# A change to a kernel

A Trainium2 kernel in raw Bass. Each change is traced through the code before it is run; then its result is given, and at the end why.

## The inputs

The reference program's inputs, by name, type and shape:

~~~text
x: float32 [4, 512, 256]
fside_16xSxS_0: float32 [16, 512, 512]
cond_64: float32 [4, 64]
mask_BxS_bk0: bool [4, 512]
mask_BxS_bf1: bool [4, 512]
L0_cond_g_in: float32 [256]
L0_cond_null_attn_bias: float32 [16]
L0_cond_Wq: float32 [256, 1024]
L0_cond_Wkv: float32 [256, 128]
L0_cond_Wo: float32 [1024, 256]
L0_cond_g_out: float32 [256]
L0_ffn_weight: float32 [256, 256]
L1_cond_g_norm: float32 [256]
L1_cond_Wq: float32 [256, 1024]
L1_cond_Wkv: float32 [256, 128]
L1_cond_q_scale: float32 [64]
L1_cond_k_scale: float32 [64]
L1_cond_null_attn_bias: float32 [16]
L1_cond_w0: float32 [1, 256]
L1_cond_b0: float32 [256]
L1_cond_g0: float32 [256]
L1_cond_w1: float32 [256, 256]
L1_cond_b1: float32 [256]
L1_cond_g1: float32 [256]
L1_cond_w2: float32 [256, 16]
L1_cond_b2: float32 [16]
L1_cond_Wout: float32 [1024, 256]
L1_cond_g_out: float32 [256]
L1_ffn_w_router: float32 [256, 8]
L1_ffn_w1: float32 [8, 256, 1024]
L1_ffn_w2: float32 [8, 1024, 256]
L1_ffn_bias: float32 [1, 1, 256]
L2_cond_wt: float32 [8, 256]
L2_cond_wg: float32 [8, 64]
L2_cond_w_gate: float32 [8, 256, 128]
L2_cond_w_up: float32 [8, 256, 128]
L2_cond_w_down: float32 [8, 128, 256]
L2_cond_sw_gate: float32 [256, 256]
L2_cond_sw_up: float32 [256, 256]
L2_cond_sw_down: float32 [256, 256]
L2_ffn_Wr: float32 [256, 8]
L2_ffn_W1: float32 [8, 256, 1024]
L2_ffn_W2: float32 [8, 1024, 256]
L3_cond_g_norm: float32 [256]
L3_cond_Wq: float32 [256, 1024]
L3_cond_Wkv: float32 [256, 128]
L3_cond_q_scale: float32 [64]
L3_cond_k_scale: float32 [64]
L3_cond_null_attn_bias: float32 [16]
L3_cond_w0: float32 [1, 256]
L3_cond_b0: float32 [256]
L3_cond_g0: float32 [256]
L3_cond_w1: float32 [256, 256]
L3_cond_b1: float32 [256]
L3_cond_g1: float32 [256]
L3_cond_w2: float32 [256, 16]
L3_cond_b2: float32 [16]
L3_cond_Wout: float32 [1024, 256]
L3_cond_g_out: float32 [256]
L3_ffn_gate_w: float32 [8, 256]
L3_ffn_w1: float32 [8, 256, 512]
L3_ffn_w2: float32 [8, 512, 256]
L3_ffn_w3: float32 [8, 256, 512]
~~~

## The kernel

This version passes the check below. Parts that the changes do not touch are left out, as marked.

~~~python
from contextlib import ExitStack, contextmanager
import concourse.bass as bass
from concourse import mybir
F32 = mybir.dt.float32
BF16 = mybir.dt.bfloat16
I32 = mybir.dt.int32
U8 = mybir.dt.uint8
ALU = mybir.AluOpType
ACT = mybir.ActivationFunctionType
AX = mybir.AxisListType
ds = bass.ds
P = 128
B, S, D = 4, 512, 256
T = B * S
NT = T // P
QT = S // P
KD = D // P
H, DH = 16, 64
# ... lines 19 to 23 left out
class Memory:
# ... lines 25 to 36 left out
    def sb(self, name, shape, dt=F32):
        return self.stack.enter_context(self.nc.sbuf_tensor(f"{self.prefix}_{name}", shape, dt))
    def ps(self, name, shape, dt=F32):
        return self.stack.enter_context(self.nc.psum_tensor(f"{self.prefix}_{name}", shape, dt))
    def sem(self, name):
        self.semaphores.append(self.nc.alloc_semaphore(name=f"{self.prefix}_{name}"))
        return self.semaphores[-1]
    def start_at_one(self, *semaphores):
        for semaphore in semaphores:
            self.nc.gpsimd.sem_inc(semaphore, 1)
# ... lines 47 to 69 left out
def make_constants(nc, c, x):
    with ExitStack() as stack:
        m = Memory(nc, stack, "const")
        filled = m.sem("filled")
        done = m.sem("done")
# ... lines 75 to 79 left out
        def _(pool):
            pool.memset(c.ident[:], 0.0).then_inc(filled, 1)
            pool.memset(c.before[:], 1.0).then_inc(filled, 1)
            pool.memset(c.ones_b[:], 1.0).then_inc(done, 1)
# ... lines 84 to 86 left out
            pool.affine_select(out=c.ident[:], in_=c.ident[:], compare_op=ALU.not_equal, fill=1.0, base=0,
# ... lines 88 to 91 left out
def relative_bias(nc, c, layers):
    with ExitStack() as stack:
        m = Memory(nc, stack, "rel")
        J = range(len(layers))
# ... lines 96 to 100 left out
        hid, act, act_t = each("hid", [P, QT, D]), each("act", [P, QT, D]), each("act_t", [P, KD, S])
        stats, mv = each("stats", [P, QT, 6]), each("mv", [P, QT, 2])
        out_row = each("out_row", [H, REV])
        t_ps = [m.ps(f"t_ps{j}", [P, KD, S]) for j in J]
        h_ps = [m.ps(f"h_ps{j}", [P, QT, D]) for j in J]
        o_ps = [h_ps[j][0:H, 0:S // D, :].rearrange("p t d -> p (t d)") for j in J]
        loaded = [m.sem(f"loaded{j}") for j in J]
        rev_stored = [m.sem(f"rev_stored{j}") for j in J]
        names = "dist_made link mv_ready rooting rstd_ready pre_ready act_ready t_ready t_copied h_ready o_ready row_ready".split()
        (dist_made, link_s, mv_ready, rooting, rstd_ready, pre_ready, act_ready, t_ready, t_copied, h_ready, o_ready, row_ready) = (m.sem(x) for x in names)
# ... lines 111 to 126 left out
        def _(pool):
            pool.iota(dist_i[:], pattern=[[-P, QT]], base=S - 1, channel_multiplier=-1).then_inc(dist_made, 1)
# ... lines 129 to 133 left out
        def _(dve):
# ... lines 135 to 154 left out
            def copy_turned(n, j):
                dve.wait_ge(t_ready, N * n + j + 1)
                for k in range(KD):
                    nc.vector.tensor_copy(act_t[j][:, k, :], t_ps[j][:, k, :]).then_inc(t_copied, 1)
            dve.wait_ge(dist_made, 1)
            link(nc.vector.tensor_copy(dist[:], dist_i[:]))
            for j in J:
                nc.vector.memset(out_row[j][:, S:REV], NEG).then_inc(row_ready, 1)
# ... lines 163 to 183 left out
            for j in J:
                dve.wait_ge(o_ready, j + 1)
                nc.vector.tensor_scalar(out_row[j][:, 0:S], o_ps[j], b2[j][:, 0:1], None, ALU.add).then_inc(row_ready, 1)
# ... lines 187 to 195 left out
        def _(pe):
            for n in range(2):
                for j in J:
                    pe.wait_ge(act_ready, N * n + j + 1)
                    if n:
                        pe.wait_ge(t_copied, KD * (j + 1))
                    for k in range(KD):
                        for t in range(QT):
                            last = nc.tensor.transpose(t_ps[j][:, k, t * P:(t + 1) * P], act[j][:, t, k * P:(k + 1) * P], c.ident[:])
                    last.then_inc(t_ready, 1)
                for j in J:
                    pe.wait_ge(t_copied, KD * (N * n + j + 1))
# ... lines 208 to 214 left out
                    else:
                        for k in range(KD):
                            last = nc.tensor.matmul(o_ps[j], w2[j][:, k, :], act_t[j][:, k, :], start=(k == 0), stop=(k == KD - 1))
                        last.then_inc(o_ready, 1)
NULLS = 2 * DH + H
def attention_inputs(nc, c, l, w, cond, mask, stack, block):
# ... lines 221 to 224 left out
    wq = m.sb("wq", [P, KD, H * DH])
# ... lines 226 to 228 left out
    null_k, nsq, nn = m.sb("null_k", [P, DH]), m.sb("nsq", [P, DH]), m.sb("nn", [P, 1])
    qs, ks = m.sb("qs", [P, DH]), m.sb("ks", [P, DH])
    stats, mv = m.sb("stats", [P, B, QT, 6]), m.sb("mv", [P, B, QT, 2])
    xn = c.h
    kf, ksq, kn = m.sb("kf", [P, B, QT, DH]), m.sb("ksq", [P, QT, DH]), m.sb("kn", [P, B, QT])
    kdup = [m.sb(f"kdup{n}", [P, QT, 2, DH]) for n in range(2)]
    sq = [m.sb(f"sq{n}", [P, H, DH]) for n in range(2)]
    q_sb = [m.sb(f"q_sb{n}", [P, H, DH]) for n in range(4)] if cosine else None
    qn = m.sb("qn", [P, NT, H])
    x_ps = m.ps("x_ps", [P, KD, S])
    q_ps = [m.ps(f"q_ps{n}", [P, 2, S]) for n in range(2)]
    qt_ps = m.ps("qt_ps", [P, HP, P])
    names = "loaded cleared link xn_ready xt_ready xt_copied kv_ready kv_read kdup_ready kt_ready kt_copied wn_ready".split()
    (loaded, cleared, link_s, xn_ready, xt_ready, xt_copied, kv_ready, kv_read, kdup_ready, kt_ready, kt_copied, wn_ready) = (m.sem(s) for s in names)
    names = "mv_ready rooting rstd_ready null_summed null_floored null_root k_summed k_floored k_root q_summed q_floored q_root".split()
    (mv_ready, rooting, rstd_ready, null_summed, null_floored, null_root, k_summed, k_floored, k_root, q_summed, q_floored, q_root) = (m.sem(s) for s in names)
    names = "q_ready q_copied q_squared q_kept qt_ready qt_copied_a qt_copied_v nsn_scaled nsn_ready".split()
    (q_ready, q_copied, q_squared, q_kept, qt_ready, qt_copied_a, qt_copied_v, nsn_scaled, nsn_ready) = (m.sem(s) for s in names)
# ... lines 247 to 249 left out
    def _(sp):
# ... lines 251 to 255 left out
        sp.dma_start(wkv[:, :, 0:2 * DH], w["Wkv"].rearrange("(k p) n -> p k n", p=P)).then_inc(loaded, 16)
        sp.dma_start(wq[:], w["Wq"].rearrange("(k p) n -> p k n", p=P)).then_inc(loaded, 16)
        for n in range(2):
            sp.dma_start(mask_w[DH * n:DH * n + 1, :], mask.rearrange("b s -> (b s)").rearrange("(a n) -> a n", a=1)).then_inc(loaded, 16)
        sp.dma_start(null_bias[:], row(w["null_attn_bias"])).then_inc(loaded, 16)
    def nulls_of(b, n):
        return c.nsn[:, b, n, :]
    @block.gpsimd
    def _(pool):
        pool.memset(c.kmask[:], 0.0).then_inc(cleared, 1)
# ... lines 266 to 292 left out
    def _(dve):
# ... lines 294 to 298 left out
        def null_and_mask():
# ... lines 300 to 307 left out
            for n in range(2):
                at = slice(DH * n, DH * n + 1)
                link(nc.vector.tensor_scalar(c.kmask[at, :, :], mask_u[at, :].rearrange("a (b s) -> a b s", b=B), 1.0, -NEG,
# ... lines 311 to 314 left out
            flat = wq[:].rearrange("p k (h d) -> p (k h) d", d=DH)
            pair = null_k[:].unsqueeze(1).to_broadcast([P, H, DH])
            for k in range(KD):
                link(nc.vector.scalar_tensor_tensor(out=sq[k][:], in0=flat[:, H * k:H * (k + 1), :], scalar=-1.0 if cosine else -DH ** -0.5, in1=pair,
                                                    op0=ALU.mult, op1=ALU.mult))
                nc.vector.tensor_reduce(wkv[:, k, 2 * DH:], sq[k][:], AX.X, ALU.add).then_inc(wn_ready, 1)
# ... lines 321 to 339 left out
        def keys(b):
            dve.wait_ge(kv_read, 3 * (b + 1))
            if cosine:
                dve.wait_ge(k_root, b + 1)
                link(nc.vector.tensor_tensor(kf[:, b, :, :], kf[:, b, :, :], kn[:, b, :].unsqueeze(2).to_broadcast([P, QT, DH]), ALU.mult))
            if b >= 2:
                dve.wait_ge(kt_ready, b - 1)
            for n in range(2):
                if cosine:
                    nc.vector.tensor_tensor(kdup[b % 2][:, :, n, :], kf[:, b, :, :], ks[:].unsqueeze(1).to_broadcast([P, QT, DH]), ALU.mult).then_inc(kdup_ready, 1)
                else:
                    nc.vector.tensor_scalar(kdup[b % 2][:, :, n, :], kf[:, b, :, :], DH ** -0.5, None, ALU.mult).then_inc(kdup_ready, 1)
# ... lines 352 to 354 left out
        def keep_q(t):
            dve.wait_ge(q_copied, t + 1)
            dve.wait_ge(q_root, t + 1)
            nc.vector.tensor_tensor(q_sb[t % 4][:], q_sb[t % 4][:], qn[:, t, :].unsqueeze(2).to_broadcast([P, H, DH]), ALU.mult).then_inc(q_kept, 1)
        def take_qt(n):
            b, i = wide_q[n]
            dve.wait_ge(q_ready, n + 1)
            nc.vector.tensor_copy(c.qt[:, i, S * b:S * (b + 1)], q_ps[n // 2 % 2][:, n % 2, :]).then_inc(qt_copied_v, 1)
# ... lines 363 to 395 left out
    def _(a):
        def take_xt(b):
            a.wait_ge(xt_ready, b + 1)
            for k in range(KD):
                nc.scalar.activation(c.xt[:, k, S * b:S * (b + 1)], x_ps[:, k, :], ACT.Copy, scale=g[:, k:k + 1]).then_inc(xt_copied, 1)
        def take_kv(b):
            a.wait_ge(kv_ready, b + 1)
            kv = x_ps[:].rearrange("p k s -> p (k s)").rearrange("p (k s) -> p k s", k=KD)[:, :, 0:2 * NULLS].rearrange("p k (t n) -> p k t n", n=NULLS)
            nc.scalar.activation(kf[:, b, :, :].rearrange("p (k t) d -> p k t d", k=KD), kv[:, :, :, 0:DH], ACT.Copy).then_inc(kv_read, 1)
            nc.scalar.activation(c.v[:, QT * b:QT * (b + 1), :].rearrange("p (k t) d -> p k t d", k=KD), kv[:, :, :, DH:2 * DH], ACT.Copy).then_inc(kv_read, 1)
            nc.scalar.activation(c.nsn[:, b, :, :].rearrange("p (k t) d -> p k t d", k=KD), kv[:, :, :, 2 * DH:], ACT.Copy).then_inc(kv_read, 1)
        def take_kt(b):
            a.wait_ge(kt_ready, b + 1)
            nc.scalar.activation(c.kt[:, b, :], x_ps[:, 0, :], ACT.Copy).then_inc(kt_copied, 1)
        def take_q(t):
# ... lines 411 to 414 left out
            nc.scalar.activation(q_sb[t % 4][:].rearrange("p h d -> p (h d)"), flat, ACT.Copy).then_inc(q_copied, 1)
# ... lines 416 to 420 left out
        def turned_q(t):
            a.wait_ge(qt_ready, t + 1)
            nc.scalar.activation(c.qt[:, :, P * t:P * (t + 1)], qt_ps[:], ACT.Copy).then_inc(qt_copied_a, 1)
        def take_qt(n):
            b, i = wide_q[n]
            a.wait_ge(q_ready, n + 1)
            nc.scalar.activation(c.qt[:, i, S * b:S * (b + 1)], q_ps[n // 2 % 2][:, n % 2, :], ACT.Copy).then_inc(qt_copied_a, 1)
# ... lines 428 to 458 left out
    def _(pe):
        def turn_x(b):
# ... lines 461 to 463 left out
            for k in range(KD):
                for t in range(QT):
                    last = nc.tensor.transpose(x_ps[:, k, t * P:(t + 1) * P], xn[:, QT * b + t, k * P:(k + 1) * P], c.ident[:])
            last.then_inc(xt_ready, 1)
        def project_kv(b):
# ... lines 469 to 471 left out
            for t in range(QT):
                tok = slice(S * b + t * P, S * b + (t + 1) * P)
                for k in range(KD):
                    last = nc.tensor.matmul(x_ps[:, t // 2, NULLS * (t % 2):NULLS * (t % 2 + 1)], c.xt[:, k, tok], wkv[:, k, :], start=(k == 0), stop=(k == KD - 1))
            last.then_inc(kv_ready, 1)
        def turn_k(b):
            pe.wait_ge(kdup_ready, 2 * (b + 1))
            pe.wait_ge(kv_read, 3 * (b + 1))
            if b + 1 < B:
                pe.wait_ge(xt_copied, KD * (b + 2))
            for t in range(QT):
                last = nc.tensor.transpose(x_ps[:, 0, t * P:(t + 1) * P], kdup[b % 2][:, t, :, :].rearrange("p n d -> p (n d)"), c.ident[:])
            last.then_inc(kt_ready, 1)
        def project_q(t):
            if t >= 2:
                pe.wait_ge(q_copied, t - 1)
                pe.wait_ge(q_squared, t - 1)
            for n in range(2):
                for k in range(KD):
                    last = nc.tensor.matmul(q_ps[t % 2][:, n, :], c.xt[:, k, P * t:P * (t + 1)], wq[:, k, S * n:S * (n + 1)], start=(k == 0), stop=(k == KD - 1))
            last.then_inc(q_ready, 1)
        def turn_q(t):
            pe.wait_ge(q_kept, t + 1)
            if t:
                pe.wait_ge(qt_copied_a, t)
            for i in range(HP):
                last = nc.tensor.transpose(qt_ps[:, i, :], q_sb[t % 4][:, 2 * i:2 * i + 2, :].rearrange("p h d -> p (h d)"), c.ident[:])
            last.then_inc(qt_ready, 1)
        def project_qt(n):
            b, i = wide_q[n]
            if n >= 4:
                pe.wait_ge(qt_copied_v if n % 2 else qt_copied_a, n // 2 - 1)
            for k in range(KD):
                last = nc.tensor.matmul(q_ps[n // 2 % 2][:, n % 2, :], wq[:, k, P * i:P * (i + 1)], c.xt[:, k, S * b:S * (b + 1)], start=(k == 0), stop=(k == KD - 1))
            last.then_inc(q_ready, 1)
        pe.wait_ge(loaded, 16 * n_loads)
        turn_x(0)
        for b in range(B):
            pe.wait_ge(xt_copied, KD * (b + 1))
            if cosine:
                for j in range(QT):
                    t = QT * b + j
                    project_q(t)
                    if j == 0:
                        project_kv(b)
                    if j == 2 and b + 1 < B:
                        turn_x(b + 1)
                    if j == 3:
                        turn_k(b)
                    if t >= 2:
                        turn_q(t - 2)
            else:
                for i in range(HP):
                    project_qt(HP * b + i)
                    if i == 1:
                        project_kv(b)
                    if i == 4 and b + 1 < B:
                        turn_x(b + 1)
                    if i == 7:
                        turn_k(b)
        if cosine:
            for t in (NT - 2, NT - 1):
                turn_q(t)
def rounds(engine, n, one):
    one(0, True, False)
    with engine.Fori(1, n - 1) as i:
        one(i, False, False)
    one(n - 1, False, True)
def counted(engine, value):
    return value if isinstance(value, int) else engine.to_reg(value)
def attention(nc, c, l, bias_of, causal_select):
    cosine = l != 0
    ORDER = (0, 3, 1, 2)
# ... lines 545 to 551 stand in the diff
            bias = [[m.sb(f"bias{n}{hh}", [P, S]) for hh in range(2)] for n in range(2)]
# ... lines 553 to 580 stand in the diff
        def taken_by_vector(p):
            return steps[p][1] == 0 or p % 2 == 1
        @block.sync
        def _(sp):
            if cosine:
                sp.wait_ge(c.bands_stored, 32)
            for i in range(HP):
                if i >= 2:
                    sp.wait_ge(s_read, 2 * ROUND * (i - 1))
                if cosine:
                    for hh in range(2):
                        sp.dma_start(bias[i % 2][hh][:], bias_of(i, hh)).then_inc(bias_loaded[i % 2][0], 16)
                else:
                    for q in ORDER:
                        for hh in range(2):
                            sp.dma_start(bias[i % 2][hh][q][:], bias_of(i, hh, q)).then_inc(bias_loaded[i % 2][q], 16)
        @block.gpsimd
        def _(pool):
            def select(i, q):
                if causal_select:
                    pool.wait_ge(bias_loaded[i % 2][q], 32 * (i // 2 + 1))
                    for hh in range(2):
                        diag = bias[i % 2][hh][q][:, P * q:P * (q + 1)]
                        pool.affine_select(out=diag, in_=diag, compare_op=ALU.is_ge, fill=NEG, base=0,
                                           pattern=[[-1, P]], channel_multiplier=1).then_inc(bias_ready, 1)
            for q in ORDER[0:2]:
                select(0, q)
            for G in range(NG):
                if G + 2 < NG:
                    i, q, _ = steps[B * (G + 2)]
                    select(i, q)
                pool.wait_ge(s_read, 2 * B * (G + 1))
                pool.tensor_tensor(group_ap(c.p_null, G), group_ap(nmax, G), group_ap(c.nsn, G), ALU.subtract).then_inc(null_less, 1)
                pool.wait_ge(null_ready, G + 1)
                pool.wait_ge(p_ready, 2 * B * (G + 1))
# ... lines 616 to 622 stand in the diff
        @block.vector
        def _(dve):
            def largest(p):
                i, q, b = steps[p]
                n = P * (q + 1)
                if p % B == 0:
                    if causal_select:
                        dve.wait_ge(bias_ready, 2 * (p // B + 1))
                    elif p % ROUND == 0:
                        dve.wait_ge(bias_loaded[i % 2][0], 32 * (i // 2 + 1))
                for hh in range(2):
                    h = 2 * i + hh
# ... lines 635 to 666 stand in the diff
            def exponentials(p):
                i, q, b = steps[p]
                n = P * (q + 1)
# ... lines 670 to 700 stand in the diff
            def scores(p):
                i, q, b = steps[p]
                n = P * (q + 1)
# ... lines 704 to 742 stand in the diff
            scores(1)
# ... lines 744 to 755 stand in the diff
    g = m.sb("g", [P, D])
    null_v = m.sb("null_v", [P, 1])
    null_cols = m.sb("null_cols", [P, HP, H])
    null_w = m.sb("null_w", [H, D])
    pn_t = m.sb("pn_t", [H, 2, S])
    yn = m.sb("yn", [P, 2, QT, D])
    stats, mv = m.sb("stats", [P, QT, 6]), m.sb("mv", [P, QT, 2])
    y_ps = [m.ps(f"y_ps{n}", [P, QT, D]) for n in range(2)]
    two_banks = m.ps("two_banks", [P, KD, S])
    pn_ps, nw_ps = two_banks[:, 0, :], two_banks[:, 1, 0:D]
    loaded, cleared, cols_ready, nw_ready, nw_copied = (m.sem(x) for x in ("loaded", "cleared", "cols_ready", "nw_ready", "nw_copied"))
    pn_ready, pn_copied, y_ready, yn_ready, h_ready, link_s = (m.sem(x) for x in ("pn_ready", "pn_copied", "y_ready", "yn_ready", "h_ready", "link"))
    mv_ready, rooting, rstd_ready = m.sem("mv_ready"), m.sem("rooting"), m.sem("rstd_ready")
    @block.sync
    def _(sp):
        sp.dma_start(wo[:], w_out.rearrange("(c p) n -> p c n", p=P)).then_inc(loaded, 16)
        sp.dma_start(g[:], row(g_out)).then_inc(loaded, 16)
        for n in range(2):
            sp.dma_start(null_v[DH * n:DH * (n + 1), :], cond[1:2, :].rearrange("a d -> d a")).then_inc(loaded, 16)
        for dst, src, semaphore in later:
            sp.dma_start(dst, src).then_inc(semaphore, 16)
    @block.gpsimd
    def _(pool):
        pool.memset(null_cols[:], 0.0).then_inc(cleared, 1)
        pool.wait_ge(loaded, 64)
        for b in range(B):
            pool.wait_ge(mv_ready, QT * (b + 1))
            inverse_root(pool, c, mv[:, :, 1], ALU.add, EPS, rooting, b + 1, rstd_ready)
            pool.wait_ge(yn_ready, QT * (b + 1))
            pool.tensor_tensor(c.h[:, QT * b:QT * (b + 1), :], yn[:, b % 2, :, :], g[:].unsqueeze(1).to_broadcast([P, QT, D]),
                               ALU.mult).then_inc(h_ready, 1)
        pool.wait_ge(h_ready, B)
    @block.scalar
    def _(a):
        a.wait_ge(nw_ready, 1)
        nc.scalar.activation(null_w[:], nw_ps[0:H, :], ACT.Copy).then_inc(nw_copied, 1)
        for b in range(B):
            a.wait_ge(pn_ready, b + 1)
            if b >= 2:
                a.wait_ge(y_ready, b - 1)
            nc.scalar.activation(pn_t[:, b % 2, :], pn_ps[0:H, :], ACT.Copy).then_inc(pn_copied, 1)
    @block.vector
    def _(dve):
        linked = [0]
        def link(ins):
            linked[0] += 1
            ins.then_inc(link_s, 1)
            dve.wait_ge(link_s, linked[0])
        dve.wait_ge(loaded, 64)
        dve.wait_ge(cleared, 1)
        flat = null_cols[:].rearrange("p c h -> p (c h)")
        for n in range(2):
            rows = slice(DH * n, DH * (n + 1))
            nc.vector.tensor_copy(flat[rows, n:n + (H + 2) * (HP - 1) + 1:H + 2], null_v[rows, :].to_broadcast([DH, HP])).then_inc(cols_ready, 1)
        for b in range(B):
            dve.wait_ge(y_ready, b + 1)
            for t in range(QT):
                nc.vector.bn_stats(stats[:, t, :], y_ps[b % 2][:, t, :]).then_inc(link_s, 1)
            linked[0] += QT
            dve.wait_ge(link_s, linked[0])
            for t in range(QT):
                nc.vector.bn_aggr(mv[:, t, :], stats[:, t, :]).then_inc(mv_ready, 1)
            dve.wait_ge(rstd_ready, b + 1)
            if b >= 2:
                dve.wait_ge(h_ready, b - 1)
            for t in range(QT):
                nc.vector.tensor_scalar(yn[:, b % 2, t, :], y_ps[b % 2][:, t, :], mv[:, t, 0:1], mv[:, t, 1:2],
                                        ALU.subtract, ALU.mult).then_inc(yn_ready, 1)
    @block.tensor
    def _(pe):
        pe.wait_ge(loaded, 64)
# ... lines 827 to 830 left out
        for b in range(B):
            if b >= 1:
                pe.wait_ge(pn_copied, b)
            for q in range(QT):
                last = nc.tensor.transpose(pn_ps[0:H, P * q:P * (q + 1)], c.p_null[:, b, q, :], c.ident[:])
# ... lines 836 to 841 left out
            for q in range(QT):
                for p in range(HP):
                    nc.tensor.matmul(y_ps[b % 2][:, q, :], c.out_t[:, p, S * b + P * q:S * b + P * (q + 1)], wo[:, p, :],
# ... lines 845 to 848 left out
class TernaryLinear:
    def __init__(self, nc, c, weight, stack):
# ... lines 851 to 853 left out
        self.part, self.scale = m.sb("part", [P, 1]), m.sb("scale", [P, 1])
        self.h_t = m.sb("h_t", [P, 2, KD, S])
        self.s_ps = m.ps("s_ps", [P, 1])
        names = "loaded part_ready sum_ready w_ready wt_ready wt_copied ht_ready ht_copied y_ready x_ready link".split()
        (self.loaded, self.part_ready, self.sum_ready, self.w_ready, self.wt_ready, self.wt_copied, self.ht_ready, self.ht_copied,
         self.y_ready, self.x_ready, self.link_s) = (m.sem(x) for x in names)
    def prepare(self, block):
        nc, c, w, part, scale = self.nc, self.c, self.w, self.part, self.scale
# ... lines 862 to 866 left out
        def _(dve):
# ... lines 868 to 874 left out
            dve.wait_ge(self.sum_ready, 1)
            link(nc.vector.tensor_scalar(scale[:], self.s_ps[:], 1.0 / (D * D), EPS, ALU.mult, ALU.max))
            link(nc.vector.reciprocal(part[:], scale[:]))
# ... lines 878 to 881 left out
        def _(pe):
            pe.wait_ge(self.part_ready, 1)
            nc.tensor.matmul(self.s_ps[:], c.ones_f[:], part[:], start=True, stop=True).then_inc(self.sum_ready, 1)
    def apply(self, block, h_ready, h_ps, y_ps, y_read):
        nc, c, w, w_t, h_t = self.nc, self.c, self.w, self.w_t, self.h_t
        @block.vector
        def _(dve):
            for b in range(B):
                dve.wait_ge(self.y_ready, b + 1)
                nc.vector.scalar_tensor_tensor(out=c.x[:, QT * b:QT * (b + 1), :], in0=y_ps[b % 2][:], scalar=self.scale[:, 0:1],
# ... lines 892 to 894 left out
        def _(a):
            a.wait_ge(self.wt_ready, 1)
            for k in range(KD):
                nc.scalar.activation(w_t[:, k, :], h_ps[:, k, 0:D], ACT.Copy).then_inc(self.wt_copied, 1)
            for b in range(B):
# ... lines 900 to 902 left out
                for k in range(KD):
                    nc.scalar.activation(h_t[:, b % 2, k, :], h_ps[:, k, :], ACT.Copy).then_inc(self.ht_copied, 1)
        @block.tensor
        def _(pe):
            pe.wait_ge(self.w_ready, 1)
            for k in range(KD):
                for o in range(KD):
                    last = nc.tensor.transpose(h_ps[:, k, P * o:P * (o + 1)], w[:, o, P * k:P * (k + 1)], c.ident[:])
            last.then_inc(self.wt_ready, 1)
            pe.wait_ge(self.wt_copied, KD)
            for b in range(B):
# ... lines 914 to 916 left out
                for k in range(KD):
                    for t in range(QT):
                        last = nc.tensor.transpose(h_ps[:, k, P * t:P * (t + 1)], c.h[:, QT * b + t, P * k:P * (k + 1)], c.ident[:])
# ... lines 920 to 932 left out
def shared(nc, stack):
    c = Shared()
    m = Memory(nc, stack, "all")
    c.ident, c.ones_f, c.minus_half = m.sb("ident", [P, P]), m.sb("ones_f", [P, P]), m.sb("minus_half", [P, 1])
    c.before, c.ones_b = m.sb("before", [P, P], BF16), m.sb("ones_b", [P, P], BF16)
# ... lines 938 to 940 left out
    c.x_loaded, c.bands_stored, c.rows_cleared = m.sem("x_loaded"), m.sem("bands_stored"), m.sem("rows_cleared")
    return c
def attention_memory(nc, stack, c, l):
    m = Memory(nc, stack, f"mem{l}")
    c.kt = m.sb("kt", [P, B, S])
    c.v = m.sb("v", [P, NT, DH])
    c.kmask = m.sb("kmask", [P, B, S], BF16)
    c.nsn, c.p_null = m.sb("nsn", [P, B, QT, H]), m.sb("p_null", [P, B, QT, H])
    c.qt = m.sb("qt", [P, HP, T])
    c.out_t = c.qt
def band_bias(band):
    def bias_of(i, hh):
        return band[i * 2 + hh, :, :]
# ... lines 954 to 960 left out
def route(nc, c, mx, src, w_router, sorted_rows, r, ahead, stack, block, after=None, beside=None, cond=None, w_cond=None):
# ... lines 962 to 964 left out
    g_t, wg_t = m.sb("g_t", [DH, B]), m.sb("wg_t", [DH, E])
# ... lines 966 to 979 left out
    x_ps = [m.ps(f"x_ps{n}", [P, S]) for n in range(2)]
    l_ps, r_ps = m.ps("l_ps", [P, NT, E]), m.ps("r_ps", [P, NT + 1, E])
    w_ps = r_ps[:, 0:KD, :]
    names = "loaded iota_ready iota_f wt_ready wr_ready xt_ready xt_copied logits_ready lg_ready exp_ready sel_ready rank_ready pos_ready link".split()
    (loaded, iota_ready, iota_f, wt_ready, wr_ready, xt_ready, xt_copied, logits_ready, lg_ready, exp_ready, sel_ready, rank_ready,
     pos_ready, link_s) = (m.sem(x) for x in names)
# ... lines 986 to 1016 left out
    def _(a):
        if mx.by_rows:
            a.wait_ge(wt_ready, 1)
            nc.scalar.activation(wr[:], w_ps, ACT.Copy).then_inc(wr_ready, 1)
        for b in range(B):
            for k in range(KD):
                a.wait_ge(xt_ready, KD * b + k + 1)
                nc.scalar.activation(c.xt[:, k, S * b:S * (b + 1)], x_ps[k][:], ACT.Copy).then_inc(xt_copied, 1)
        a.wait_ge(lg_ready, 1)
        nc.scalar.activation(ex[:], ex[:], ACT.Exp, scale=mx.temperature).then_inc(exp_ready, 1)
# ... lines 1027 to 1029 left out
    def _(pe):
        if mx.by_rows:
            pe.wait_ge(loaded, 16 * n_loads)
            for k in range(KD):
                last = nc.tensor.transpose(w_ps[:, k, :], wr_rows[:, P * k:P * (k + 1)], c.ident[0:E, 0:E])
            last.then_inc(wt_ready, 1)
        for b in range(B + 1):
            if b < B:
                if after is not None:
                    pe.wait_ge(after[0], after[1] * QT * (b + 1))
                for k in range(KD):
                    if b >= 1:
                        pe.wait_ge(xt_copied, KD * (b - 1) + k + 1)
                    for t in range(QT):
                        last = nc.tensor.transpose(x_ps[k][:, P * t:P * (t + 1)], src[:, QT * b + t, P * k:P * (k + 1)], c.ident[:])
                    last.then_inc(xt_ready, 1)
            if b >= 1:
# ... lines 1047 to 1051 left out
                for t in range(QT * (b - 1), QT * b):
# ... lines 1053 to 1055 left out
                    if cond is not None:
                        last = nc.tensor.matmul(l_ps[:, t, :], g_t[:, b - 1:b].to_broadcast([DH, P]), wg_t[:], start=False, stop=True)
# ... lines 1058 to 1060 left out
        for t in range(NT):
            last = nc.tensor.matmul(r_ps[:, t + 1:, :], c.ones_b[:], sel[:, t:t + 1, :].to_broadcast([P, NT - t, E]), start=False, stop=(t == NT - 1))
# ... lines 1063 to 1066 left out
    def _(dve):
# ... lines 1068 to 1080 left out
        for k in range(mx.top):
            link(V.tensor_reduce(top[k][:], lg[:], AX.X, ALU.max))
            if k == 0:
                link(V.tensor_tensor(ex[:], lg[:], wide(top[0]), ALU.subtract))
                dve.sem_inc(lg_ready, 1)
# ... lines 1086 to 1140 left out
class CapacityWeights:
    def __init__(self, nc, stack, mx, w1, w2):
# ... lines 1143 to 1145 left out
        self.w1_loaded, self.w2_loaded = ([m.sem(f"{x}_loaded{n}") for n in range(2)] for x in ("w1", "w2"))
# ... lines 1147 to 1150 left out
def experts_by_capacity(nc, c, mx, cw, sorted_rows, expert_rows, r, func, bias=None):
    cap, F = mx.cap, mx.hidden
    FC, CT = F // P, cap // P
    w1_sb, w2_sb, w1_loaded, w2_loaded = cw.w1_sb, cw.w2_sb, cw.w1_loaded, cw.w2_loaded
    with ExitStack() as stack:
# ... lines 1156 to 1160 left out
        x_ps = [m.ps(f"x_ps{k}", [P, S]) for k in range(KD)]
        h_ps = [m.ps(f"h_ps{n}", [P, S]) for n in range(4)]
        y_ps = [m.ps(f"y_ps{n}", [P, 2, D]) for n in range(2)]
        xs_loaded = [m.sem(f"xs_loaded{n}") for n in range(2)]
        bias_sb = m.sb("bias", [P, D]) if bias is not None else None
        names = "xt_ready xt_copied h_ready hid_ready y_ready y_copied bias_loaded prepared".split()
        (xt_ready, xt_copied, h_ready, hid_ready, y_ready, y_copied, bias_loaded, prepared) = (m.sem(x) for x in names)
# ... lines 1168 to 1175 left out
        def _(sp):
# ... lines 1177 to 1180 left out
            if bias is not None:
                sp.dma_start(bias_sb[:], row(bias.rearrange("a b d -> (a b d)"))).then_inc(bias_loaded, 16)
# ... lines 1183 to 1192 left out
        def _(pool):
            for rows in r.rows:
                pool.memset(rows[:], 0.0).then_inc(prepared, 1)
            if bias is not None:
                pool.wait_ge(bias_loaded, 16)
                pool.tensor_tensor(c.x[:], c.x[:], bias_sb[:].unsqueeze(1).to_broadcast([P, NT, D]), ALU.add).then_inc(prepared, 1)
            if r.rows:
                pool.wait_ge(prepared, len(r.rows) + (bias is not None))
# ... lines 1201 to 1209 left out
        def _(pe):
            def turn(i, n):
                pe.wait_ge(xs_loaded[n], i * 16 + 16)
                for k in range(KD):
                    pe.wait_ge(xt_copied, i * (2 * KD) + KD * n + 1)
                    for t in range(CT):
                        last = nc.tensor.transpose(x_ps[k][:, P * t:P * (t + 1)], xs[n][:, t, P * k:P * (k + 1)], c.ident[:])
                    last.then_inc(xt_ready, 1)
# ... lines 1218 to 1238 left out
            def one(i, last):
                first_products(i, 0)
                turn(i, 1)
                second_products(i, 0)
                first_products(i, 1)
                if not last:
                    turn(i + 1, 0)
                second_products(i, 1)
            turn(0, 0)
# ... lines 1248 to 1280 left out
class TileWeights:
    def __init__(self, nc, stack, mx, weights):
        m = Memory(nc, stack, f"tw_{mx.name}")
        F, FC = mx.hidden, mx.hidden // P
# ... lines 1285 to 1287 left out
        self.loaded = m.sem("loaded")
        self.loads = [(t[:], w.rearrange("e (k p) f -> p (e k) f", p=P), self.loaded)
                      for t, w in zip((self.wa, self.wb, self.wd), weights)]
def experts_by_tile(nc, c, mx, tw, sorted_rows, expert_rows, r):
    F = mx.hidden
    FC = F // P
    G = 4
    wa, wb, wd = tw.wa, tw.wb, tw.wd
    with ExitStack() as stack:
# ... lines 1297 to 1304 left out
        a_ps = [m.ps(f"a_ps{n}", [P, 512]) for n in range(2)]
        b_ps = [m.ps(f"b_ps{n}", [P, 512]) for n in range(2)]
        x_ps = m.ps("x_ps", [P, KD, P])
        t_ps = m.ps("t_ps", [P, FC, P])
        y_ps = [m.ps(f"y_ps{n}", [P, D]) for n in range(2)]
        xs_loaded = [m.sem(f"xs_loaded{n}") for n in range(G)]
        R = mx.tiles // G
        stored, stored_0 = zip(*(m.pool_dma_sem(f"stored{n}", R) for n in range(G)))
        names = "xt_ready xt_copied ab_ready act_ready lin_ready hid_ready ht_ready ht_copied y_ready y_copied".split()
        (xt_ready, xt_copied, ab_ready, act_ready, lin_ready, hid_ready, ht_ready, ht_copied, y_ready, y_copied) = (m.sem(x) for x in names)
# ... lines 1315 to 1318 left out
        def _(sp):
# ... lines 1320 to 1323 left out
            with sp.Fori(0, R - 1) as i:
                for n in range(G):
                    turned = sp.to_reg(i * G + n + 1)
                    sp.wait_ge(xt_ready, 1)
                    sp.wait_ge(xt_ready, turned)
# ... lines 1329 to 1340 left out
        def _(pe):
            def expert_of(t):
                return pe.value_load(r.owner[0:1, ds(t, 1)], min_val=0, max_val=E - 1)
            def turn_x(i, n, first):
                pe.wait_ge(xs_loaded[n % G], i * 16 + 16 * (n // G + 1))
                for k in range(KD):
                    last = nc.tensor.transpose(x_ps[:, k, :], xs[n % G][:, P * k:P * (k + 1)], c.ident[:])
                last.then_inc(xt_ready, 1)
            def first_products(i, n, first, expert):
                pe.wait_ge(xt_copied, i * G + n + 1)
                for ps, w in ((a_ps, wa), (b_ps, wb)):
                    for k in range(KD):
                        last = nc.tensor.matmul(ps[n % 2][:, 0:F], xs_t[n % 2][:, k, :], w[:].rearrange("p (e k) f -> p k e f", k=KD)[:, k, ds(expert, 1), :].rearrange("p a f -> p (a f)"),
                                                start=(k == 0), stop=(k == KD - 1))
                last.then_inc(ab_ready, 1)
            def turn_hidden(i, n, first):
                pe.wait_ge(hid_ready, i * G + n + 1)
                for f in range(FC):
                    last = nc.tensor.transpose(t_ps[:, f, :], hid[n % 2][:, P * f:P * (f + 1)], c.ident[:])
# ... lines 1360 to 1382 left out
        def _(a):
            def one(i, first, last):
                for n in range(G + (2 if last else 0)):
                    if n < G:
# ... lines 1387 to 1391 left out
                        nc.scalar.activation(act[n % 2][:], a_ps[n % 2][:, 0:F], ACT.Copy if mx.gate else ACT.Silu).then_inc(act_ready, 1)
                    if n < G + 1 and not (first and n < 1):
# ... lines 1394 to 1397 left out
                        nc.scalar.activation(hid_t[v % 2][:], t_ps[:], ACT.Copy).then_inc(ht_copied, 1)
                    if not (first and n < 2):
# ... lines 1400 to 1403 left out
                        nc.scalar.activation(ys[v % G][:], y_ps[v % 2][:], ACT.Copy).then_inc(y_copied, 1)
# ... lines 1405 to 1429 left out
def combine(nc, c, mx, expert_rows, r, start, dst, stack, block, rows=None):
# ... lines 1431 to 1433 left out
    cleared, added = m.sem("cleared"), m.sem("added")
    G = 4
# ... lines 1436 to 1458 left out
class SharedExpert:
    def __init__(self, nc, c, w_gate, w_up, w_down, stack):
# ... lines 1461 to 1465 left out
        self.gu_ps = [m.ps(f"gu_ps{n}", [P, 2, D]) for n in range(2)]
        self.t_ps = m.ps("t_ps", [P, KD, P])
        self.y_ps = m.ps("y_ps", [P, D])
        names = "loaded gu_ready act_ready lin_ready hid_ready ht_ready ht_copied y_ready h_ready".split()
        (self.loaded, self.gu_ready, self.act_ready, self.lin_ready, self.hid_ready, self.ht_ready, self.ht_copied, self.y_ready,
         self.h_ready) = (m.sem(x) for x in names)
# ... lines 1472 to 1474 left out
    def tensor(self, pe):
        nc = self.nc
        for t in range(NT + 2):
# ... lines 1478 to 1485 left out
            if 1 <= t <= NT:
# ... lines 1487 to 1490 left out
                for f in range(KD):
                    last = nc.tensor.transpose(self.t_ps[:, f, :], self.hid[v % 2][:, P * f:P * (f + 1)], self.c.ident[:])
# ... lines 1493 to 1501 left out
    def scalar(self, a):
        nc = self.nc
        for t in range(NT + 2):
            if t < NT:
# ... lines 1506 to 1508 left out
                nc.scalar.activation(self.act[t % 2][:], self.gu_ps[t % 2][:, 0, :], ACT.Copy).then_inc(self.act_ready, 1)
            if 1 <= t <= NT:
# ... lines 1511 to 1513 left out
                nc.scalar.activation(self.hid_t[(t - 1) % 2][:], self.t_ps[:], ACT.Copy).then_inc(self.ht_copied, 1)
# ... lines 1515 to 1538 left out
def clear_rows(nc, c, rows):
    with ExitStack() as stack:
        m = Memory(nc, stack, "clr")
        zeroed = m.sem("zeroed")
# ... lines 1543 to 1557 left out
def build(nc, d, out):
# ... lines 1559 to 1569 left out
    with ExitStack() as stack:
        stack.enter_context(nc.allow_non_contiguous_dma(reason="short vectors by column"))
        c = shared(nc, stack)
        rows = scratch("sorted", [max(mx.rows for mx in mixtures.values()), D])
        done = scratch("expert", [max(mx.rows for mx in mixtures.values()), D])
        make_constants(nc, c, d["x"])
        bands = {l: scratch(f"band{l}", [H, P, S]) for l in (1, 3)}
        revs = {l: scratch(f"rev{l}", [H, REV]) for l in (1, 3)}
        relative_bias(nc, c, [(group(f"L{l}_cond_"), revs[l]) for l in (1, 3)])
        later = [(bands[l], bass.AP(tensor=revs[l].tensor, offset=P - 1, ap=[[REV, H], [-1, P], [1, S]]), c.bands_stored) for l in (1, 3)]
# ... lines 1580 to 1597 left out
        attend(0, w, d["mask_BxS_bk0"], lambda i, hh, q: given[i * 2 + hh, P * q:P * (q + 1), 0:P * (q + 1)],
# ... lines 1599 to 1602 left out
        with ExitStack() as routed:
            r_c2, r_f2 = Routing(nc, routed, c2), Routing(nc, routed, f2)
            with ExitStack() as inner:
# ... lines 1606 to 1610 left out
                experts_by_capacity(nc, c, f1, cw, rows, done, r_f1, ACT.Gelu_apprx_tanh, bias=w["bias"])
# ... lines 1612 to 1631 left out
        with ExitStack() as inner:
# ... lines 1633 to 1637 left out
            with stage(nc) as (stack, block):
                added, per_tile = combine(nc, c, f3, done, r, c.x, c.x, stack, block)
                out_stored = Memory(nc, stack, "end").sem("out_stored")
# ... lines 1641 to 1646 left out
def kernel(**inputs):
# ... lines 1648 to 1659 left out
    out = nc.dram_tensor("out_0_dram", (B, S, D), F32, kind="ExternalOutput").ap()
# ... lines 1661 to 1663 left out
~~~

## The check

Each version is built for the chip and then run in the instruction-level simulator with its race detector on. The run must end, and the outputs must be finite and agree with the reference within bounds. A version can fail by a data race, a semaphore race, a deadlock, NaN or inf, wrong values, a read of memory that it has not written, or a refusal by the build. The simulator fills memory that was never written with NaN and refuses most reads of bytes that still belong to an earlier tile.

## Change 1, to the kernel above

~~~diff
--- before.py
+++ after.py
@@ -545,7 +545,6 @@
     NG = HP * QT
     NP = NG * B
     ROUND = QT * B
-    LAG = 3
     with ExitStack() as stack:
         m = Memory(nc, stack, f"att{l}")
         if cosine:
@@ -553,28 +552,33 @@
         else:
             bias = [[[m.sb(f"bias{n}{hh}{q}", [P, P * (q + 1)]) for q in range(QT)] for hh in range(2)] for n in range(2)]
         sc = [c.h[:, QT * n:QT * (n + 1), :].rearrange("p t d -> p (t d)").rearrange("p (h s) -> p h s", h=2) for n in range(4)]
-        pr = [m.sb(f"pr{n}", [P, 2, S]) for n in range(3)]
+        pr = [m.sb(f"pr{n}", [P, 2, S]) for n in range(4)]
         pt = [m.sb(f"pt{n}", [P, 2 * S]) for n in range(4)]
         nmax, rsum, rinv = (m.sb(x, [P, B, QT, H]) for x in ("nmax", "rsum", "rinv"))
         rexp = m.sb("rexp", [P, B, 2, DH])
         rb_sb = m.sb("rb_sb", [P, B, P])
-        s_ps = [[m.ps(f"s_ps{n}{hh}", [P, S]) for hh in range(2)] for n in range(2)]
-        pt_ps = m.ps("pt_ps", [P, 2, 2 * QT, DH])
+        s_ps = [m.ps(f"s_ps{n}", [P, S]) for n in range(3)]
+        t_ps = [m.ps(f"t_ps{n}", [P, 2, 2 * QT, DH]) for n in range(2)]
         o_ps = m.ps("o_ps", [P, B, P])
-        rb_ps = m.ps("rb_ps", [P, B, P])
         bias_loaded = [[m.sem(f"bias_loaded{n}{q}") for q in range(1 if cosine else QT)] for n in range(2)]
-        names = ("bias_ready s_ready s_read p_ready pt_ready pt_copied pv_done null_less null_ready sum_ready rinv_ready rexp_ready "
-                 "rb_ready rb_copied out_ready null_out").split()
-        (bias_ready, s_ready, s_read, p_ready, pt_ready, pt_copied, pv_done, null_less, null_ready, sum_ready, rinv_ready, rexp_ready,
-         rb_ready, rb_copied, out_ready, null_out) = (m.sem(x) for x in names)
+        names = ("bias_ready s_ready s_read p_ready turned pv_done null_less null_ready sum_ready rinv_ready rexp_ready "
+                 "out_ready null_out").split()
+        (bias_ready, s_ready, s_read, p_ready, turned, pv_done, null_less, null_ready, sum_ready, rinv_ready, rexp_ready,
+         out_ready, null_out) = (m.sem(x) for x in names)
+        t_copied = [m.sem(f"t_copied{n}") for n in range(2)]
         block = stack.enter_context(nc.Block())
         steps = [(i, q, b) for i in range(HP) for q in ORDER for b in range(B)]
         def bias_ap(i, q, hh):
             return bias[i % 2][hh][:, P * (QT - 1 - q):S] if cosine else bias[i % 2][hh][q][:]
-        def turned(p):
+        def turn_of(p):
+            return p + max(0, (p - 2) // B)
+        def turn_of_sums(G):
+            return min((B + 1) * G + B + 2, NP + G)
+        def turned_tile(e, blocks):
+            return t_ps[e % 2][:, :, 0:blocks, :].rearrange("p n c s -> p c n s")
+        def pt_and_turned(p):
             blocks = 2 * (steps[p][1] + 1)
-            return (pt[p % 4][:, 0:P * blocks].rearrange("p (c n s) -> p c n s", n=2, s=DH),
-                    pt_ps[:, :, 0:blocks, :].rearrange("p n c s -> p c n s"))
+            return pt[p % 4][:, 0:P * blocks].rearrange("p (c n s) -> p c n s", n=2, s=DH), turned_tile(turn_of(p), blocks)
         def group_ap(tile, G):
             i, q, _ = steps[B * G]
             return tile[:, :, q, 2 * i:2 * i + 2]
@@ -616,7 +620,7 @@
                 pool.tensor_tensor(group_ap(rsum, G), group_ap(rsum, G), group_ap(c.p_null, G), ALU.add).then_inc(sum_ready, 1)
                 pool.wait_ge(rinv_ready, G + 1)
                 if G:
-                    pool.wait_ge(rb_ready, G)
+                    pool.wait_ge(turned, 2 * (turn_of_sums(G - 1) + 1))
                 pool.tensor_copy(rexp[:], group_ap(rinv, G).unsqueeze(3).to_broadcast([P, B, 2, DH])).then_inc(rexp_ready, 1)
                 pool.tensor_tensor(group_ap(c.p_null, G), group_ap(c.p_null, G), group_ap(rinv, G), ALU.mult).then_inc(null_out, 1)
             pool.wait_ge(null_out, NG)
@@ -635,32 +639,34 @@
                     dve.wait_ge(s_ready, 2 * p + hh + 1)
                     if p >= 4:
                         dve.wait_ge(p_ready, 2 * (p - 4) + hh + 1)
-                    nc.vector.tensor_tensor_reduce(sc[p % 4][:, hh, 0:n], s_ps[p % 2][hh][:, 0:n], bias_ap(i, q, hh), -1.0, c.nsn[:, b, q, h:h + 1],
+                    nc.vector.tensor_tensor_reduce(sc[p % 4][:, hh, 0:n], s_ps[(2 * p + hh) % 3][:, 0:n], bias_ap(i, q, hh), -1.0, c.nsn[:, b, q, h:h + 1],
                                                    ALU.add, ALU.min, nmax[:, b, q, h:h + 1]).then_inc(s_read, 1)
             def take_pt(p):
-                dve.wait_ge(pt_ready, 2 * (p + 1))
+                e = turn_of(p)
+                dve.wait_ge(turned, 2 * (e + 1))
                 if p >= 4:
                     dve.wait_ge(pv_done, p - 3)
-                nc.vector.tensor_copy(*turned(p)).then_inc(pt_copied, 1)
+                nc.vector.tensor_copy(*pt_and_turned(p)).then_inc(t_copied[e % 2], 1)
             def invert(G):
                 dve.wait_ge(sum_ready, G + 1)
                 nc.vector.reciprocal(group_ap(rinv, G), group_ap(rsum, G)).then_inc(rinv_ready, 1)
             def put_out(G):
                 i, q, _ = steps[B * G]
-                dve.wait_ge(rb_copied, G + 1)
+                e = turn_of_sums(G)
+                dve.wait_ge(t_copied[e % 2], e // 2 + 1)
                 dve.wait_ge(pv_done, B * (G + 1))
                 nc.vector.tensor_tensor(c.out_t[:, i, :].rearrange("p (b q s) -> p b q s", b=B, q=QT)[:, :, q, :],
                                         o_ps[:], rb_sb[:], ALU.mult).then_inc(out_ready, 1)
             largest(0)
-            for p in range(NP + 4):
+            for p in range(NP + B + 1):
+                if p % B == 0 and p > B:
+                    put_out(p // B - 2)
                 if p + 1 < NP:
                     largest(p + 1)
-                if 1 <= p <= NP and taken_by_vector(p - 1):
-                    take_pt(p - 1)
-                if p % B == 0 and p:
+                if 2 <= p < NP + 2 and taken_by_vector(p - 2):
+                    take_pt(p - 2)
+                if p % B == 1 and p > B:
                     invert(p // B - 1)
-                if p % B == 2 and p > B:
-                    put_out(p // B - 1)
             dve.wait_ge(out_ready, NG)
         @block.scalar
         def _(a):
@@ -670,31 +676,33 @@
                 for hh in range(2):
                     h = 2 * i + hh
                     a.wait_ge(s_read, 2 * p + hh + 1)
-                    if p >= 3 and hh == 0:
-                        a.wait_ge(pt_ready, 2 * (p - 2))
-                    nc.scalar.activation(pr[p % 3][:, hh, 0:n], sc[p % 4][:, hh, 0:n], ACT.Exp, scale=-1.0, bias=nmax[:, b, q, h:h + 1],
+                    if p >= 4 and hh == 0:
+                        a.wait_ge(turned, 2 * (turn_of(p - 4) + 1))
+                    nc.scalar.activation(pr[p % 4][:, hh, 0:n], sc[p % 4][:, hh, 0:n], ACT.Exp, scale=-1.0, bias=nmax[:, b, q, h:h + 1],
                                          accum_out=rsum[:, b, q, h:h + 1]).then_inc(p_ready, 1)
             def null_keys(G):
                 a.wait_ge(null_less, G + 1)
                 nc.scalar.activation(group_ap(c.p_null, G), group_ap(c.p_null, G), ACT.Exp).then_inc(null_ready, 1)
             def take_pt(p):
-                a.wait_ge(pt_ready, 2 * (p + 1))
+                e = turn_of(p)
+                a.wait_ge(turned, 2 * (e + 1))
                 if p >= 4:
                     a.wait_ge(pv_done, p - 3)
-                nc.scalar.activation(*turned(p), ACT.Copy).then_inc(pt_copied, 1)
+                nc.scalar.activation(*pt_and_turned(p), ACT.Copy).then_inc(t_copied[e % 2], 1)
             def take_rb(G):
-                a.wait_ge(rb_ready, G + 1)
+                e = turn_of_sums(G)
+                a.wait_ge(turned, 2 * (e + 1))
                 if G:
                     a.wait_ge(out_ready, G)
-                nc.scalar.activation(rb_sb[:], rb_ps[:], ACT.Copy).then_inc(rb_copied, 1)
+                nc.scalar.activation(rb_sb[:].rearrange("p c (n s) -> p c n s", n=2), turned_tile(e, B), ACT.Copy).then_inc(t_copied[e % 2], 1)
             for p in range(NP + 4):
                 if p < NP:
                     exponentials(p)
                 if p < NP and p % B == B - 1:
                     null_keys(p // B)
-                if 1 <= p <= NP and not taken_by_vector(p - 1):
-                    take_pt(p - 1)
-                if p % B == 2 and p > B:
+                if 2 <= p < NP + 2 and not taken_by_vector(p - 2):
+                    take_pt(p - 2)
+                if p % B == 3 and p > B:
                     take_rb(p // B - 1)
         @block.tensor
         def _(pe):
@@ -704,39 +712,46 @@
                 tok = slice(S * b + P * q, S * b + P * (q + 1))
                 for hh in range(2):
                     d = slice(DH * hh, DH * (hh + 1))
-                    if p >= 2:
-                        pe.wait_ge(s_read, 2 * (p - 2) + hh + 1)
-                    nc.tensor.matmul(s_ps[p % 2][hh][:, 0:n], c.ones_b[d, :], c.kmask[d, b, 0:n], start=True, stop=False)
+                    k = 2 * p + hh
+                    if k >= 3:
+                        pe.wait_ge(s_read, k - 2)
+                    nc.tensor.matmul(s_ps[k % 3][:, 0:n], c.ones_b[d, :], c.kmask[d, b, 0:n], start=True, stop=False)
                 for hh in range(2):
                     d = slice(DH * hh, DH * (hh + 1))
-                    nc.tensor.matmul(s_ps[p % 2][hh][:, 0:n], c.qt[d, i, tok], c.kt[d, b, 0:n], start=False, stop=True).then_inc(s_ready, 1)
+                    k = 2 * p + hh
+                    nc.tensor.matmul(s_ps[k % 3][:, 0:n], c.qt[d, i, tok], c.kt[d, b, 0:n], start=False, stop=True).then_inc(s_ready, 1)
             def turn(p):
                 q = steps[p][1]
-                if p:
-                    pe.wait_ge(pt_copied, p)
+                e = turn_of(p)
+                if e >= 2:
+                    pe.wait_ge(t_copied[e % 2], e // 2)
                 for hh in range(2):
                     pe.wait_ge(p_ready, 2 * p + hh + 1)
                     for kb in range(q + 1):
                         for n in range(2):
                             d = slice(DH * n, DH * (n + 1))
-                            last = nc.tensor.transpose(pt_ps[:, n, (q + 1) * hh + kb, :], pr[p % 3][d, hh, P * kb:P * (kb + 1)], c.ident[d, d])
+                            last = nc.tensor.transpose(t_ps[e % 2][:, n, (q + 1) * hh + kb, :], pr[p % 4][d, hh, P * kb:P * (kb + 1)], c.ident[d, d])
                             if hh == 1 and kb == q:
-                                last.then_inc(pt_ready, 1)
+                                last.then_inc(turned, 1)
             def turn_sums(G):
+                e = turn_of_sums(G)
+                pe.wait_ge(t_copied[e % 2], e // 2)
                 pe.wait_ge(rexp_ready, G + 1)
-                if G:
-                    pe.wait_ge(rb_copied, G)
                 for b in range(B):
-                    last = nc.tensor.transpose(rb_ps[:, b, :], rexp[:, b, :, :].rearrange("p n d -> p (n d)"), c.ident[:])
-                last.then_inc(rb_ready, 1)
+                    for n in range(2):
+                        d = slice(DH * n, DH * (n + 1))
+                        last = nc.tensor.transpose(t_ps[e % 2][:, n, b, :], rexp[d, b, :, :].rearrange("p n d -> p (n d)"), c.ident[d, d])
+                        if b == B - 1:
+                            last.then_inc(turned, 1)
             def values(p):
                 _, q, b = steps[p]
-                pe.wait_ge(pt_copied, p + 1)
-                if b == 0 and p:
+                e = turn_of(p)
+                pe.wait_ge(t_copied[e % 2], e // 2 + 1)
+                if p % B == 0 and p:
                     pe.wait_ge(out_ready, p // B)
                 for kb in range(q + 1):
                     for hh in range(2):
-                        last = nc.tensor.matmul(o_ps[DH * hh:DH * (hh + 1), b, :], c.v[:, QT * b + kb, :],
+                        last = nc.tensor.matmul(o_ps[DH * hh:DH * (hh + 1), p % B, :], c.v[:, QT * b + kb, :],
                                                 pt[p % 4][:, P * ((q + 1) * hh + kb):P * ((q + 1) * hh + kb + 1)], start=(kb == 0), stop=(kb == q))
                 last.then_inc(pv_done, 1)
             scores(0)
@@ -744,12 +759,12 @@
             for p in range(NP + 4):
                 if p + 2 < NP:
                     scores(p + 2)
-                if p < NP:
-                    turn(p)
-                if p % B == 1 and p > B:
+                if 1 <= p <= NP:
+                    turn(p - 1)
+                if p % B == 2 and p > B:
                     turn_sums(p // B - 1)
-                if LAG <= p < NP + LAG:
-                    values(p - LAG)
+                if p >= 4:
+                    values(p - 4)
 def attention_output(nc, c, l, w_out, g_out, cond, later, stack, block):
     m = Memory(nc, stack, f"out{l}")
     wo = m.sb("wo", [P, HP, D])
~~~

### Trace

1. Hunks in order.
- `LAG` goes away. `pr` grows from 3 to 4 buffers. PSUM becomes `s_ps` ×3, `t_ps` ×2 and `o_ps`; `pt_ps` and `rb_ps` go.
- `pt_ready`, `rb_ready`, `pt_copied` and `rb_copied` become `turned` and `t_copied[0..1]`. New helpers are `turn_of`, `turn_of_sums`, `turned_tile` and `pt_and_turned`.
- Pool: the wait that guards `rexp` changes.
- Vector: the bank index is `(2*p+hh)%3`, `take_pt` goes two trips back, and `invert` and `put_out` move.
- Scalar: the `pr` guard, `take_pt` and `take_rb` change.
- Tensor: `scores`, `turn`, `turn_sums`, `values` and the trip order change.

2. PSUM space. `s_ps` takes 3 × 2 KiB = 3 banks. Each `t_ps` is 2·8·64·4 = 4096 bytes, so two take 4 banks. `o_ps` is 4·128·4 = 2 KiB, 1 bank. The total is 8 of 8. With three banks first, `t_ps` starts on a bank boundary, and index n picks one whole bank.

3. SBUF grows by 4 KiB per partition. The visible non-cosine attention tensors are qt 64, kt 8, v 4, kmask 4, nsn and p_null 2, bias 20, pr 16, pt 16, three statistics 3, rexp 2 and rb_sb 2: 141 KiB. `c.x` and `c.h` add 32, `c.xt` (declared on unprinted lines) 16 by its use, and constants about 1.5. That is near 190.5 KiB against about 208 usable. Weights possibly held alongside are on left-out lines, so the full total cannot be formed.

4. Turn numbering. HP = 8 gives NG = 32, NP = 128. PE trip p issues `turn(p - 1)`, then `turn_sums(p // B - 1)` at p%4==2. Through p=6 that is turns 0..5 with e=0..5, then sums(0) with e=4+2=6. `turn(6)` has e=6+1=7, `turn(9)` e=10, sums(1) at p=10 e=11, `turn(10)` e=12. At the end `turn(125)`=155, sums(30)=156, `turn(126)`=157, `turn(127)`=158 and sums(31)=min(161,159)=159. The numbers are exactly the issue order, and `min` covers the short tail.

5. Is `turned` worth 2 per turn? In `turn`, the increment fires at hh=1, kb=q for n=0 and 1. In `turn_sums` it fires at b=3 for both n. Both give 2, and the wait is `2 * (e + 1)`. The Trainium skill (TensorE page) says matmuls complete in program order, so the count also covers the earlier transposes of turn e.

6. `t_copied` is incremented by both Vector and Scalar: can the wrong increment meet a wait? Turn e waits `t_copied[e % 2] >= e // 2`, which is all earlier copies of that parity: e=2 needs 1, e=6 needs 3 (0,2,4), e=159 needs 79 (1..157). A copy of e+2 waits for turn e+2, which waited for copy e. Increments on one semaphore are therefore a chain. The waits for e//2+1 in `values` and `put_out` name copy e itself. No semaphore race follows.

7. Score banks. Product k uses bank k%3 and waits `s_read >= k - 2`, meaning read k-3 is complete. k=3 waits 1, k=17 waits 15, k=255 waits 253. Reads are by Vector alone in the same order, and its index `(2*p+hh)%3` agrees. Within `scores(1)`, k=2 opens bank 2 and k=3 waits for read 0, whose `s_ready` came from `scores(0)`; no cycle. The two open groups lie in different banks, so one start flag cannot clear the other's bits.

8. Row tiles. Bank 0 now takes k=0 from rows 0..63 and k=3 from rows 64..127. The PSUM page of the Trainium skill warns that different row tiles in one bank at once collide. Here the `s_read` wait stands between them, and `s_read` follows `s_ready` of the earlier product. In `t_ps` rows n go only to bank n, in sums as well.

9. Sums shape. `rexp[d, b, :, :]` flattened is [64,128] and its transpose is [128,64], landing in `t_ps[e % 2][:, n, b, :]`. `turned_tile(e, B)` is [128,4,2,64], and `rb_sb` viewed `p c (n s)` matches with token = 64n+s. Every block read was written by turn e. The operand `c.ident[d, d]` starts at the same partition as its input.

10. Buffer reuse. `pr[p % 4]` is written after turn_of(p-4) completes: p=4 waits 2, p=8 waits 2·(4+1)=10, p=127 waits 2·(turn_of(123)+1)=2·(153+1)=308, with turn_of(123)=123+30=153. `pt[p % 4]` waits `pv_done >= p - 3`. `rexp` waits for sums(G-1). `rb_sb` waits `out_ready >= G`. `o_ps` is rewritten at p%4==0 only after `out_ready >= p // B`, and p%B equals b by the construction of `steps`.

11. Does `put_out` overwrite live `c.qt`? `c.out_t = c.qt`. `put_out(G)` waits `pv_done >= B * (G + 1)`, which lies behind all scores of group G; other groups use other columns.

12. Deadlock, middle trips. Vector trip 5: `largest(6)` (scores in PE trip 4), take 3, `invert(0)` needing Pool after exponentials(3) and null_keys(0) of Scalar trip 3. PE trip 6: `scores(8)` needs `largest(7)` first half, Vector trip 6; sums(0) needs copy e=4 (trip 6) and `rexp_ready` 1. Scalar trip 7: null_keys(1) needs Pool past G=0, which needs `invert(0)`, reached; then take 5 if Scalar's, then `take_rb(0)`. PE trip 7: `turn(6)` needs copy e=5, then `values(3)`.

13. Vector trip 8 opens with `put_out(0)`: it needs take_rb(0) from Scalar trip 7 and `pv_done` 4 from PE trip 7. PE trip 8 `scores(10)` needs `largest(9)` after it; `turn(7)` e=8 needs `t_copied[0] >= 4`, the rb copy; `values(4)` needs `out_ready` 1. Each points backwards. Scalar's take_rb(1), trip 11, needs put_out(0), trip 8. No cycle.

14. Last trips. Takes reach 127 at trip 129, `invert(31)` trip 129, sums(31) PE trip 130, take_rb(31) Scalar trip 131, values(127) PE trip 131, `put_out(31)` Vector trip 132 = NP+B, inside `range(NP + B + 1)`. `out_ready` reaches 32.

15. Do the two copying engines meet in a bank? Copies of one parity are chained; opposite parities use different bank pairs. Vector reading `o_ps` waits for all four values, and the next `values` waits for that read. Bank collisions are excluded.

16. Weighing. No fault is found. The riskiest new access is the sums transpose into the shared `t_ps` tile, closed by `pe.wait_ge(t_copied[e % 2], e // 2)` with exact numbering. What remains is the SBUF total behind left-out lines. The forecast is a pass.

Verdict before the run: it passes the check (chance of passing: 87 in 100).

### Result

The version passed the check. It also gave the right result on a Trainium2 chip.

## Why change 1 passed

A near version failed with a data race:

~~~text
RaceCondition: Single-core race (core 0)
READ(att0_rb_sb) without proper synchronization with prior op WRITE(att0_rb_sb) which is Activation instruction #64, but this READ is only synchronized with Activation instructions through #60.
Prior Instruction I-2645 : ACT Activation wait:S[att0_turned]>=14 out=[dt.float32@att0_rb_sb_set:[[512, 128], [1, 512]]] in=[dt.float32@att0_t_ps0_set:[[1024, 128], [64, 4], [512, 2], [1, 64]], 0, 1, 0] func=ActivationFunctionType.Copy  update:S[att0_t_copied0]++1
[cut]
~~~

From that version to this one:

~~~diff
--- before.py
+++ after.py
@@ -563,7 +563,7 @@
         bias_loaded = [[m.sem(f"bias_loaded{n}{q}") for q in range(1 if cosine else QT)] for n in range(2)]
         names = ("bias_ready s_ready s_read p_ready turned pv_done null_less null_ready sum_ready rinv_ready rexp_ready "
-                 "rb_copied out_ready null_out").split()
+                 "out_ready null_out").split()
         (bias_ready, s_ready, s_read, p_ready, turned, pv_done, null_less, null_ready, sum_ready, rinv_ready, rexp_ready,
-         rb_copied, out_ready, null_out) = (m.sem(x) for x in names)
+         out_ready, null_out) = (m.sem(x) for x in names)
         t_copied = [m.sem(f"t_copied{n}") for n in range(2)]
         block = stack.enter_context(nc.Block())
@@ -574,5 +574,5 @@
             return p + max(0, (p - 2) // B)
         def turn_of_sums(G):
-            return (B + 1) * G + B + 2
+            return min((B + 1) * G + B + 2, NP + G)
         def turned_tile(e, blocks):
             return t_ps[e % 2][:, :, 0:blocks, :].rearrange("p n c s -> p c n s")
@@ -653,5 +653,6 @@
             def put_out(G):
                 i, q, _ = steps[B * G]
-                dve.wait_ge(rb_copied, G + 1)
+                e = turn_of_sums(G)
+                dve.wait_ge(t_copied[e % 2], e // 2 + 1)
                 dve.wait_ge(pv_done, B * (G + 1))
                 nc.vector.tensor_tensor(c.out_t[:, i, :].rearrange("p (b q s) -> p b q s", b=B, q=QT)[:, :, q, :],
@@ -695,5 +696,4 @@
                     a.wait_ge(out_ready, G)
                 nc.scalar.activation(rb_sb[:].rearrange("p c (n s) -> p c n s", n=2), turned_tile(e, B), ACT.Copy).then_inc(t_copied[e % 2], 1)
-                a.sem_inc(rb_copied, 1)
             for p in range(NP + 4):
                 if p < NP:
~~~

The easiest place to break is the hand-over of `rb_sb`: Scalar writes it in `take_rb`, Vector reads it in `put_out`. Here the copy itself carries `.then_inc(t_copied[e % 2], 1)`, and Vector waits `t_copied[e % 2], e // 2 + 1`. For G=0, e=6, so the wait is `t_copied[0] >= 4`: copies 0, 2, 4 and 6, the last being the `rb_sb` copy. Turn 8 itself waits for 4, so no later copy can supply the count.

The near version waited on `rb_copied`, raised by a separate `a.sem_inc(rb_copied, 1)` after the activation. The Trainium skill's PSUM page says that semaphore operations run on the sequencer, which waits only for earlier instructions to be dispatched, and that the increment must ride on the producing instruction or on a drain. This decides the case.

The message names the pair: Activation #64, waiting `att0_turned >= 14` = 2·(6+1), writes `att0_rb_sb` from `t_ps0`, while the read is ordered only through #60. That activation already had the update on `att0_t_copied0`, but `put_out` did not wait for it. Before change 1, `.then_inc(rb_copied, 1)` sat on the activation itself, which protected the read. The `min` in `turn_of_sums` is a separate repair: it changes only G=31, from 161 to 159. Without it `turn_sums(31)` would wait `t_copied[1] >= 80`, while only 79 odd copies (1..157) come before it. The message does not report that fault. The near version on a chip: not run.

The trace in hindsight. Step 6 decided it: increments of one parity form a chain, and "The waits for e//2+1 in `values` and `put_out` name copy e itself". It did not say that this holds because the increment rides on the activation, which is what the near version lost for `rb_copied`. Step 16 ranked the sums transpose as riskiest, while the near version broke at the read of `rb_sb`.

The recount agrees: turns 155 to 159, waits 79, 253 and 308, the last `put_out` at trip 132, and 141 KiB. Step 3 rested on left-out lines for `c.xt` and the weights held alongside; the build settles that doubt about space. The pass also settles the deadlock question of steps 12 to 14.

To carry over. When a change moves a hand-over between engines to another semaphore, check that the increment the reader waits for is not issued by a separate `sem_inc` after the producing instruction with no wait or explicit drain between, and that the awaited count includes that instruction.
